# A change to a kernel

A Trainium2 kernel in raw Bass. Each change is traced through the code before it is run; then its result is given, and at the end why.

## The inputs

From the reference program:

~~~python
kernel_name = 'mk_adaln_ffn_d1_seqx_r8_f404a4'
~~~

The reference program's inputs, by name, type and shape:

~~~text
x: float32 [128, 32, 512]
cond_128: float32 [128, 128]
fside_S_0: float32 [32]
L0_cond_weight: float32 [32, 8, 9]
L0_cond_c_weight: float32 [32, 128]
L0_ffn_w_gate: float32 [1376, 512]
L0_ffn_w_up: float32 [1376, 512]
L0_ffn_w_down: float32 [512, 1376]
~~~

## The kernel

This version passes the check below. Parts that the changes do not touch are left out, as marked.

~~~python
from contextlib import ExitStack
import concourse.bass as bass
from concourse import mybir
ALU = mybir.AluOpType
ACT = mybir.ActivationFunctionType
F32 = mybir.dt.float32
BF16 = mybir.dt.bfloat16
I16 = mybir.dt.int16
AX_X = mybir.AxisListType.X
P = 128
QMAX = 127.0
SMALLEST_SCALE = 1e-8
MAGIC = 12582912.0
LOW = 0x4200
PAD = 4
STEP = 8
FIRST = 2
SECOND = 5
def adaln_ffn(nc, x, x_first, x_slabs, cond_ctx_bias, taps, w_gate_up, w_down, out):
    N, C, L = x.shape
    CI = P // (2 * STEP)
    GROUPS = C // CI
    INTER = w_down.shape[1]
    assert N == P and CI == 8 and L == 512
    KT = L // P
    JT = -(-INTER // P)
    TAIL = INTER - (JT - 1) * P
    assert w_gate_up.shape == (JT * P, 2, L)
    SPAN = 512 // CI
    SPANS = L // SPAN
    SLOTS = GROUPS * SPANS
    PAIRS = SPANS // 2
    BLOCKS = (SPAN + 2 * PAD) // STEP
    REACH = STEP + 2 * PAD
    BAND = CI * REACH
    NEW = SPAN // STEP
    SLAB_BLOCKS = PAIRS * NEW + 1
    SLAB = SLAB_BLOCKS * N
    HALVES = (slice(0, P // 2), slice(P // 2, P))
# ... lines 40 to 42 left out
    TPG = CI * P
    TILES = C
    PIECES = ((0, 512), (512, 512), (1024, INTER - 1024))
    NP = len(PIECES)
    LAST_PARTS = ((0, 320), (320, L))
    H_BUFS, SG_BUFS, HQ_BUFS, HQT_BUFS, XO_BUFS, YQ_BUFS, WDQ_BUFS = 3, 2, 2, 6, 4, 4, 2
    LAG = 4
    LATE = 8
    W_SLOTS = 10
    LAST_BY_DVE = 864
    LAST = TILES - 1
    ENDING = TILES - 2
    assert ENDING == 30
    FRONT = 8
    with ExitStack() as ctx:
        def sb(name, shape, dt=F32):
            return ctx.enter_context(nc.sbuf_tensor(name, shape, dt))
        def sem(name):
            return ctx.enter_context(nc.semaphore(name))
        xq_mem = sb("xq_mem", [P, C * KT * N], BF16)
        wgu_t = sb("wgu_t", [P, 2, KT, INTER], BF16)
        wd_t = sb("wd_t", [P, JT, L], BF16)
        wd_scale_row = sb("wd_scale_row", [P, L])
        gu_scale_row = sb("gu_scale_row", [P, 2, INTER])
        sg_mem = sb("sg_mem", [P, SG_BUFS * INTER])
        slab0_taps0 = sb("slab0_taps0", [P, BAND + SLAB])
        slab1 = sb("slab1", [P, SLAB])
        y_mem = sb("y_mem", [P, CI * L])
        h_mem = sb("h_mem", [P, H_BUFS * INTER])
        hq_mem = sb("hq_mem", [P, (HQ_BUFS + HQT_BUFS) * (JT * P // 2) + 2 * L])
        yq_mem = sb("yq_mem", [P, YQ_BUFS * L], BF16)
        xo_mem = sb("xo_mem", [P, XO_BUFS * L])
        band_rest = sb("band_rest", [P, (GROUPS - 1) * BAND])
        ident = sb("ident", [P, P])
        ident_bf = sb("ident_bf", [P, P], BF16)
        small_sb = sb("small_sb", [P, N + 2 * C])
        silu_trial = sb("silu_trial", [P, 1])
        ones = nc.const_aps.tensor(1.0, [P, 512], BF16)
        shift = sb("shift", [P, C])
        gu_max = sb("gu_max", [P, JT, 9])
        gu_scale_mem = sb("gu_scale", [P, JT, 3, 4])
        gu_scale = gu_scale_mem[:, :, 0, 0:2]
        gu_inv = sb("gu_inv", [P, JT, 2])
        d_max = sb("d_max", [P, KT])
        d_scale = sb("d_scale", [P, KT])
        d_inv = sb("d_inv", [P, KT])
        y_part = sb("y_part", [P, 2, CI, SPANS // 2])
        y_max = sb("y_max", [P, 2, CI + 1])
        x_scale_mem = sb("x_scale", [P, GROUPS, 3, 4])
        x_inv = sb("x_inv", [P, GROUPS, CI + 1])
        h_max = sb("h_max", [P, C])
        last_tops = sb("last_tops", [P, 2])
        h_scale = sb("h_scale", [P, C])
        h_inv = sb("h_inv", [P, C])
        slab0 = slab0_taps0[:, BAND:]
        slab_words = [slab0, slab1[:, :]]
        slabs = [words.rearrange("p (b n) -> p b n", n=N) for words in slab_words]
        def pair_blocks(k):
            g, i = divmod(k, PAIRS)
            return slabs[g % 2][:, NEW * i:NEW * i + BLOCKS, :]
        def new_words(k):
            i = k % PAIRS
            return slice(N * (NEW * i + (1 if i else 0)), N * (NEW * i + BLOCKS))
        def x_scale_of(i):
            g, c = divmod(i, CI)
            return x_scale_mem[:, g, c // 3, c % 3:c % 3 + 1]
        def band(g):
            words = band_rest[:, BAND * (g - 1):BAND * g] if g else slab0_taps0[:, 0:BAND]
            return words.rearrange("p (c o) -> p c o", c=CI)
        xq_t = xq_mem[:, :].rearrange("p (g k t) -> p g k t", g=GROUPS, k=KT)
        y_early = xq_mem[:, 2 * CI * KT * N:].bitcast(F32)
        y = [(y_early if g == 1 else y_mem[:, :]).rearrange("p (c l) -> p c l", c=CI) for g in range(GROUPS)]
        yq = yq_mem[:, :].rearrange("p (c l) -> p c l", c=YQ_BUFS)
        W_WORDS = 2 * L
        W_LOW = 6
# ... lines 118 to 121 left out
        def low_half(words):
            return words.bitcast(BF16).rearrange("p (l h) -> p h l", h=2)[:, 0, :]
        W_LAST = hq_mem.shape[1] - INTER
        assert W_LAST >= W_WORDS * 5
        wd_in = [slab0[:, INTER * i:INTER * (i + 1)] for i in range(KT - 1)] + [hq_mem[:, W_LAST:]]
        HQ_WORDS = JT * P // 2
        assert 3 * INTER <= SLAB and WDQ_BUFS * HQ_WORDS <= XO_BUFS * L
# ... lines 129 to 132 left out
        hq_t = [hq_mem[:, b * HQ_WORDS:(b + 1) * HQ_WORDS].bitcast(BF16).rearrange("p (j n) -> p j n", n=P)
                for b in range(HQ_BUFS, HQ_BUFS + HQT_BUFS)]
        last_out = sg[(TILES - 2) % SG_BUFS][:, 0:L]
        down_out = hq_mem[:, (HQ_BUFS + HQT_BUFS) * HQ_WORDS:].rearrange("p (b l) -> p b l", b=2)
        xo = xo_mem[:, :].rearrange("p (c l) -> p c l", c=XO_BUFS)
        assert LATE * L <= SLAB and LATE % XO_BUFS == 0
        xo_late = slab0[:, 0:LATE * L].rearrange("p (c l) -> p c l", c=LATE)
        def xo_of(i):
            return xo[:, i % XO_BUFS, :] if i < TILES - LATE else xo_late[:, i - (TILES - LATE), :]
        banks = [ctx.enter_context(nc.psum_tensor(f"bank{i}", [P, 512], F32)) for i in range(8)]
        gate_bank, up_bank, down_bank = banks[0:2], banks[2:4], banks[4:6]
        xq_bank, w_bank = gate_bank, up_bank
        def conv_bank(q):
            return banks[(6, 7, 4, 5)[q % 4] if q < FRONT or q >= 3 * SPANS else (6, 7)[q % 2]]
        def conv_before(q):
            return q - 2 if FRONT + 2 <= q < 3 * SPANS + 2 else q - 4
        BY_ACT = [2, 4, 5] + list(range(8, 18)) + list(range(19, 32, 2))
        BY_DVE = [q for q in range(SLOTS) if q not in BY_ACT]
        def halves(bank):
            return bank[:, :].bitcast(BF16)
        small_in = sem("small_in")
        first_in = sem("first_in")
        second_in = sem("second_in")
        pair_in = [sem(f"pair_in{k}") for k in range(SLOTS // 2)]
        w_tile_in = [sem(f"w_tile_in{s}") for s in range(W_SLOTS)]
        wd_tile_in = [sem(f"wd_tile_in{o}") for o in range(KT)]
        ident_step = sem("ident_step")
        ctx_done = sem("ctx_done")
# ... lines 161 to 168 left out
        y_max_ready = sem("y_max_ready")
        x_scale_ready = sem("x_scale_ready")
        x_inv_ready = sem("x_inv_ready")
        y_rounded = sem("y_rounded")
        yq_ready = sem("yq_ready")
        yq_turned = [sem(f"yq_turned{b}") for b in range(YQ_BUFS)]
        xq_turned = sem("xq_turned")
        xq_copied = sem("xq_copied")
        gu_max_ready = sem("gu_max_ready")
        gu_scale_ready = sem("gu_scale_ready")
        gu_inv_ready = sem("gu_inv_ready")
        w_rounded = sem("w_rounded")
        w_turned = sem("w_turned")
        w_copied = sem("w_copied")
        d_max_ready = sem("d_max_ready")
        d_scale_ready = sem("d_scale_ready")
        d_inv_ready = sem("d_inv_ready")
        d_rounded = sem("d_rounded")
        wdq_ready = sem("wdq_ready")
        wd_turned = [sem(f"wd_turned{b}") for b in range(WDQ_BUFS)]
        wd_row_turned = sem("wd_row_turned")
        wd_row_copied = sem("wd_row_copied")
        pad_zero = sem("pad_zero")
        gate_done = sem("gate_done")
        up_done = sem("up_done")
        gate_scaled = sem("gate_scaled")
        silu_done = sem("silu_done")
        silu_scaled = sem("silu_scaled")
        h_ready = sem("h_ready")
        h_max_ready = sem("h_max_ready")
        h_scale_ready = sem("h_scale_ready")
        h_inv_ready = sem("h_inv_ready")
        last_h_rounded = sem("last_h_rounded")
        last_hq_ready = sem("last_hq_ready")
        last_tops_ready = sem("last_tops_ready")
        last_but_one_ready = sem("last_but_one_ready")
        last_ready = [sem(f"last_ready{part}") for part in range(2)]
        h_rounded = sem("h_rounded")
        hq_ready = sem("hq_ready")
        hq_turned = [sem(f"hq_turned{b}") for b in range(HQT_BUFS)]
        down_done = sem("down_done")
        down_scaled = sem("down_scaled")
        out_ready = sem("out_ready")
# ... lines 212 to 217 left out
        ROW_PARTS = ((0, 4), (4, 8), (8, JT))
        XQ_USES = [("scales", 0, 0), ("scales", 0, 1), ("tokens", 0, 0), ("scales", 1, 0), ("scales", 1, 1),
                   ("scales", 2, 0), ("scales", 2, 1)]
        XQ_BANKS = [gate_bank[0], gate_bank[1], gate_bank[0], gate_bank[1], up_bank[1], down_bank[1], down_bank[0]]
        W_LATE = 6
        BY_PE = 2
        def use(kind, part, m):
            return XQ_USES.index((kind, part, m))
        def xq_bank_of(n):
            return XQ_BANKS[n]
        def w_bank_of(j):
            return w_bank[j % 2] if j < W_LATE else down_bank[j % 2]
        LOOP = 7
        PAIRS_AT = {7: 9, 9: 10, 11: 11}
        FOURS_AT = {17: 3 * PAIRS, 19: 3 * PAIRS + 2}
        CHANNELS_AT = {7: [10, 11], 8: [12, 13], 9: [14, 15]}
        CHANNELS_AT.update({first + i: [c + 2 * i, c + 2 * i + 1]
                            for first, c in ((13, 2 * CI), (22, 3 * CI)) for i in range(CI // 2)})
        LOADS_AT = {7: 10, 9: 11, 11: 12, 13: 13, 15: 14, 17: 15}
        def spans_at(i, by):
            first = 2 * FOURS_AT.get(i, PAIRS_AT.get(i, 0))
            n = 4 if i in FOURS_AT else 2 if i in PAIRS_AT else 0
            return [q for q in range(first, first + n) if q in by]
        def down_bank_of(i):
            return banks[6 + i % 2] if TILES - 3 <= i < TILES - 1 else down_bank[i % 2]
        def conv_bank_free(engine, q):
            if q in BY_ACT:
                engine.wait_ge(conv_copied, BY_ACT.index(q) + 1)
            else:
                engine.wait_ge(y_ready, BY_DVE.index(q) + 1)
        def y_free(engine, g):
            engine.wait_ge(yq_ready, CI * (1 if g == 2 else 3) - BY_PE)
            engine.wait_ge(xq_turned, use("tokens", 0, 0) + 1)
        def rows(j):
            return P if j < JT - 1 else TAIL
        block = ctx.enter_context(nc.Block())
        @block.sync
        def _(sp):
            def load_first():
                sp.dma_start(slab0_taps0[:, 0:BAND + FIRST * N], x_first).then_inc(first_in, 16)
            def load_third():
                words = slice(SECOND * N, BLOCKS * N)
                sp.dma_start(slab0[:, words], x_slabs[0, :, words]).then_inc(pair_in[0], 16)
            def load_pair(k):
                g, i = divmod(k, PAIRS)
                if i == 0 and g == 2:
                    sp.wait_ge(wdq_ready, KT - 1)
                elif i == 0 and g == 3:
                    sp.wait_ge(conv_done, 2 * SPANS)
                words = new_words(k)
                sp.dma_start(slab_words[g % 2][:, words], x_slabs[g, :, words]).then_inc(pair_in[k], 16)
            def load_taps_of_group_1():
                sp.dma_start(band_rest[:, 0:BAND], taps[:, 0:BAND]).then_inc(taps_1_in, 16)
            def load_other_taps():
                sp.dma_start(band_rest[:, BAND:], taps[:, BAND:]).then_inc(taps_rest_in, 16)
            def load_w(j):
                if j >= W_SLOTS:
                    sp.wait_ge(w_turned, j - W_SLOTS + 1)
                sp.dma_start(w_in[j % W_SLOTS], w_gate_up[P * j:P * (j + 1), :, :])\
                    .then_inc(w_tile_in[j % W_SLOTS], 16)
            def load_w_down(o):
                if o == KT - 1:
                    sp.wait_ge(w_turned, 6)
                else:
                    sp.wait_ge(conv_done, SPANS)
                sp.dma_start(wd_in[o], w_down[P * o:P * (o + 1), :]).then_inc(wd_tile_in[o], 16)
            def turn_w_down(o):
                sp.wait_ge(wdq_ready, o + 1)
                sp.dma_start_transpose(wd_t[:, :, P * o:P * (o + 1)], wdq[o % WDQ_BUFS])\
                    .then_inc(wd_turned[o % WDQ_BUFS], 16)
            def turn_yq(n):
                g, c = divmod(n, CI)
                sp.wait_ge(yq_ready, n - BY_PE + 1)
                sp.dma_start_transpose(xq_t[:, g, :, P * c:P * (c + 1)], yq[:, n % YQ_BUFS, :])\
                    .then_inc(yq_turned[n % YQ_BUFS], 16)
            def load_residual(i):
                if i < XO_BUFS:
                    for b in range(WDQ_BUFS):
                        sp.wait_ge(wd_turned[b], 16 * KT // WDQ_BUFS)
                sp.dma_start(xo[:, i % XO_BUFS, :], x[:, i, :]).then_inc(residual_in[i % XO_BUFS], 16)
            def turn_hq(i):
                sp.wait_ge(hq_ready, i + 1)
                if i == 0:
                    sp.wait_ge(pad_zero, WDQ_BUFS + HQ_BUFS)
                if i == TILES - 1:
                    sp.wait_ge(last_hq_ready, 1)
                if i >= HQT_BUFS:
                    sp.wait_ge(down_done, i - HQT_BUFS + 1)
                sp.dma_start_transpose(hq_t[i % HQT_BUFS], hq[i % HQ_BUFS]).then_inc(hq_turned[i % HQT_BUFS], 16)
            def load_late_residuals():
                sp.wait_ge(conv_done, 3 * SPANS)
                sp.dma_start(xo_late, x[:, TILES - LATE:TILES, :]).then_inc(late_residuals_in, 16)
            def store(i):
                if i < TILES - 2:
                    sp.wait_ge(out_ready, i + 1)
                else:
                    sp.wait_ge(last_but_one_ready, 1)
                sp.dma_start(out[:, i, :], xo_of(i))\
                    .then_inc(stored[i % XO_BUFS] if i < TILES - LATE else late_stored, 16)
            def store_end_of_last():
                cols = slice(*LAST_PARTS[1])
                sp.wait_ge(last_ready[1], 1)
                sp.dma_start(out[:, TILES - 1, cols], xo_of(TILES - 1)[:, cols]).then_inc(late_stored, 16)
            def next_residual(i):
                if XO_BUFS <= i < TILES - LATE:
                    sp.wait_ge(stored[i % XO_BUFS], 16 * (i // XO_BUFS))
                    load_residual(i)
# ... lines 325 to 333 left out
            load_w(2)
            load_w(3)
            load_w(4)
            load_pair(5)
            load_w(5)
            load_w(6)
            load_pair(6)
            load_w(7)
            load_w(8)
            load_w(9)
            load_w(10)
            load_pair(7)
            load_w_down(0)
            load_w_down(1)
            load_w_down(2)
            load_w_down(3)
            load_other_taps()
            turn_yq(2)
            turn_yq(3)
            turn_yq(4)
            turn_w_down(0)
            turn_yq(5)
            turn_yq(6)
            turn_w_down(1)
            turn_w_down(2)
            load_pair(8)
            turn_hq(0)
            turn_w_down(3)
            turn_yq(7)
            turn_hq(1)
            load_pair(9)
            turn_hq(2)
            turn_hq(3)
            load_residual(2)
            load_residual(3)
            load_residual(0)
            turn_hq(4)
            load_residual(1)
            turn_yq(8)
            store(0)
            turn_hq(5)
            next_residual(4)
# ... lines 376 to 395 left out
            for b in range(XO_BUFS):
                sp.wait_ge(stored[b], 16 * ((TILES - LATE) // XO_BUFS))
            sp.wait_ge(late_stored, 16 * (LATE + 1))
        @block.gpsimd
        def _(pool):
            pool.memset(ident[:, :], 0.0).then_inc(ident_step, 1)
            pool.memset(ident_bf[:, :], 0.0).then_inc(ident_step, 1)
            pool.wait_ge(ident_step, 2)
            for m in (ident, ident_bf):
                pool.affine_select(out=m[:, :], in_=m[:, :], compare_op=ALU.not_equal, fill=1.0, base=0,
                                   pattern=[[-1, P]], channel_multiplier=1).then_inc(ident_step, 1)
            def round_w(j):
                r = rows(j)
                pool.wait_ge(gu_inv_ready, j + 1)
                for m in range(2):
                    wj = w_in[j % W_SLOTS][0:r, m, :]
                    last = pool.tensor_scalar(wj, wj, gu_inv[0:r, j, m:m + 1], MAGIC + LOW, ALU.mult, ALU.add)
                last.then_inc(w_rounded, 1)
            def convert_down(o):
                pool.wait_ge(d_rounded, o + 1)
                if o >= WDQ_BUFS:
                    pool.wait_ge(wd_turned[o % WDQ_BUFS], 16 * (o // WDQ_BUFS))
                pool.tensor_scalar(wdq[o % WDQ_BUFS][:, 0:INTER], wd_in[o], -MAGIC, 1.0, ALU.add, ALU.mult)\
                    .then_inc(wdq_ready, 1)
            def convert_y(n):
                g, c = divmod(n, CI)
                pool.wait_ge(y_rounded, n + 1)
                if n >= BY_PE + YQ_BUFS:
                    pool.wait_ge(yq_turned[n % YQ_BUFS], 16 * ((n - BY_PE) // YQ_BUFS))
                pool.tensor_scalar(yq[:, n % YQ_BUFS, :], y[g][:, c, :], -MAGIC, 1.0, ALU.add, ALU.mult)\
                    .then_inc(yq_ready, 1)
            for b in range(WDQ_BUFS):
                pool.memset(wdq[b][:, INTER:JT * P], 0.0).then_inc(pad_zero, 1)
            def shift_span(q):
                g, i = divmod(q, SPANS)
                span = y[g][:, :, SPAN * i:SPAN * (i + 1)]
                pool.wait_ge(shift_ready, 1)
                pool.wait_ge(conv_copied, BY_ACT.index(q) + 1)
                pool.tensor_tensor(span, span, shift[:, CI * g:CI * (g + 1)].unsqueeze(2).broadcast_to([P, CI, SPAN]),
                                   ALU.add).then_inc(y_shifted, 1)
            def scale_silu(i, p):
                at, n = PIECES[p]
                s = sg[i % SG_BUFS][:, at:at + n]
                if i == 0:
                    pool.wait_ge(xq_copied, use("scales", p, 1) + 1)
                pool.wait_ge(silu_done, NP * i + p + 1)
                pool.tensor_tensor(s, s, gu_scale_row[:, 1, at:at + n], ALU.mult).then_inc(silu_scaled, 1)
            def add_residual(i):
                if i < TILES - LATE:
                    pool.wait_ge(residual_in[i % XO_BUFS], 16 * (i // XO_BUFS + 1))
                else:
                    pool.wait_ge(late_residuals_in, 16)
                pool.wait_ge(down_scaled, i + 1)
                pool.tensor_tensor(xo_of(i), xo_of(i), down_out[:, i % 2, :], ALU.add).then_inc(out_ready, 1)
            def add_first_of_last():
                cols = slice(*LAST_PARTS[0])
                pool.wait_ge(last_down_scaled, 1)
                pool.tensor_tensor(xo_of(LAST)[:, cols], xo_of(LAST)[:, cols], last_out[:, cols], ALU.add)\
                    .then_inc(last_ready[0], 1)
            def clear_pads():
                pool.wait_ge(w_turned, JT)
                for b in range(HQ_BUFS):
                    pool.memset(hq[b][:, INTER:JT * P], 0.0).then_inc(pad_zero, 1)
# ... lines 459 to 540 left out
        def _(act):
            words = slice(FIRST * N, SECOND * N)
            act.dma_start(slab0[:, words], x_slabs[0, :, words]).then_inc(second_in, 16)
            act.dma_start(small_sb[:, :], cond_ctx_bias).then_inc(small_in, 16)
            act.activation(silu_trial[:, :], ones[:, 0:1], ACT.Silu)
            def copy_span(q):
                g, i = divmod(q, SPANS)
                if g >= 2 and q == min(p for p in BY_ACT if p // SPANS == g):
                    y_free(act, g)
                act.wait_ge(conv_done, q + 1)
                act.activation(y[g][:, :, SPAN * i:SPAN * (i + 1)],
                               conv_bank(q)[:, :].rearrange("p (c l) -> p c l", c=CI), ACT.Copy).then_inc(conv_copied, 1)
            def round_y(n):
                g, c = divmod(n, CI)
                yc = y[g][:, c, :]
                act.wait_ge(x_inv_ready, g + 1)
                act.activation(yc, yc, ACT.Copy, bias=MAGIC + (LOW if n < BY_PE else 0), scale=x_inv[:, g, c:c + 1])\
                    .then_inc(y_rounded, 1)
            def round_down(o):
                act.wait_ge(d_inv_ready, o + 1)
                act.activation(wd_in[o], wd_in[o], ACT.Copy, bias=MAGIC, scale=d_inv[:, o:o + 1])\
                    .then_inc(d_rounded, 1)
            def copy_gate_up(j):
                r = rows(j)
                act.wait_ge(w_turned, j + 1)
                src = w_bank_of(j)[:, :].bitcast(I16).rearrange("p (m k r) -> p m k r", m=2, k=KT)
                act.activation(wgu_t[:, :, :, P * j:P * j + r].rearrange("p m k r -> p (m k) r"),
                               src[:, :, :, 0:r].rearrange("p m k r -> p (m k) r"), ACT.Copy, bias=-float(LOW))\
                    .then_inc(w_copied, 1)
            def copy_xq(n):
                kind, part, m = XQ_USES[n]
                act.wait_ge(xq_turned, n + 1)
                bank = xq_bank_of(n)
                if kind == "scales":
                    first, last = P * ROW_PARTS[part][0], min(P * ROW_PARTS[part][1], INTER)
                    act.activation(gu_scale_row[:, m, first:last], bank[:, 0:last - first], ACT.Copy).then_inc(xq_copied, 1)
                else:
                    act.activation(xq_t[:, 0, :, 2 * P * m:2 * P * (m + 1)],
                                   bank[:, :].bitcast(I16).rearrange("p (k t) -> p k t", k=KT), ACT.Copy,
                                   bias=-float(LOW)).then_inc(xq_copied, 1)
            def copy_down_row():
                act.wait_ge(wd_row_turned, 1)
                act.activation(wd_scale_row[:, :], down_bank[1][:, :], ACT.Copy).then_inc(wd_row_copied, 1)
            def silu(i, p):
                at, n = PIECES[p]
                s = sg[i % SG_BUFS][:, at:at + n]
                act.wait_ge(gate_scaled, NP * i + p + 1)
                act.activation(s, s, ACT.Silu, scale=x_scale_of(i)).then_inc(silu_done, 1)
            def round_h(i):
                hi = h[i % H_BUFS][:, LAST_BY_DVE if i == TILES - 1 else 0:]
                act.wait_ge(h_inv_ready, i + 1)
                act.activation(hi, hi, ACT.Copy, bias=MAGIC, scale=h_inv[:, i:i + 1]).then_inc(h_rounded, 1)
            def convert_h(i):
                act.wait_ge(h_rounded, i + 1)
                if i >= HQ_BUFS:
                    act.wait_ge(hq_turned[(i - HQ_BUFS) % HQT_BUFS], 16 * ((i - HQ_BUFS) // HQT_BUFS + 1))
                first = LAST_BY_DVE if i == TILES - 1 else 0
                act.activation(hq[i % HQ_BUFS][:, first:INTER], h[i % H_BUFS][:, first:], ACT.Copy, bias=-MAGIC)\
                    .then_inc(hq_ready, 1)
            copy_span(2)
            copy_span(4)
            copy_span(5)
            copy_span(8)
# ... lines 604 to 620 left out
            copy_span(12)
            copy_span(13)
            copy_gate_up(6)
            copy_gate_up(7)
            copy_xq(3)
            copy_xq(4)
            copy_gate_up(8)
            copy_gate_up(9)
            copy_gate_up(10)
            silu(0, 0)
            copy_xq(5)
            copy_xq(6)
            silu(0, 1)
            round_y(5)
            silu(0, 2)
            silu(1, 0)
            round_down(0)
            round_down(1)
            silu(1, 1)
            silu(1, 2)
            silu(2, 0)
            silu(2, 1)
            round_down(2)
            silu(2, 2)
            silu(3, 0)
            round_y(6)
            silu(3, 1)
            copy_span(14)
            copy_span(15)
            round_h(0)
            convert_h(0)
            silu(3, 2)
            silu(4, 0)
            silu(4, 1)
            round_down(3)
            silu(4, 2)
            silu(5, 0)
            round_y(7)
            silu(5, 1)
            round_h(1)
            convert_h(1)
            round_h(2)
            round_h(3)
            copy_down_row()
            convert_h(2)
            convert_h(3)
            copy_span(16)
            copy_span(17)
            round_h(4)
            silu(5, 2)
            silu(6, 0)
            silu(6, 1)
            convert_h(4)
            silu(6, 2)
            round_h(5)
            convert_h(5)
            round_y(8)
            round_y(9)
            for i in range(LOOP, ENDING):
                silu(i, 0)
                silu(i, 1)
                round_h(i - 1)
                for q in spans_at(i, BY_ACT):
                    copy_span(q)
# ... lines 685 to 700 left out
            cols = slice(*LAST_PARTS[0])
            act.wait_ge(last_ready[0], 1)
            act.dma_start(out[:, TILES - 1, cols], xo_of(TILES - 1)[:, cols]).then_inc(late_stored, 16)
        @block.vector
        def _(dve):
            def scale_of(top, scale, top_ready, scale_ready, n):
                dve.wait_ge(top_ready, n)
                dve.tensor_scalar(scale, top, 1.0 / QMAX, SMALLEST_SCALE, ALU.mult, ALU.max).then_inc(scale_ready, 1)
            def inverse_of(scale, inv, scale_ready, inv_ready, n):
                dve.wait_ge(scale_ready, n)
                dve.reciprocal(inv, scale).then_inc(inv_ready, 1)
            def weights_top(j):
                r = rows(j)
                dve.wait_ge(w_tile_in[j % W_SLOTS], 16 * (j // W_SLOTS + 1))
                dve.tensor_reduce(gu_max[0:r, j, 0:2], w_in[j % W_SLOTS][0:r, :, :], AX_X, ALU.max,
                                  apply_absolute_value=True).then_inc(gu_max_ready, 1)
            def weights_scale(j, n):
                for k in range(j, j + n):
                    r = rows(k)
                    dve.wait_ge(gu_max_ready, k + 1)
                    dve.tensor_scalar(gu_scale_mem[0:r, k, :, 0:3], gu_max[0:r, k, :], 1.0 / QMAX, SMALLEST_SCALE,
                                      ALU.mult, ALU.max).then_inc(gu_scale_ready, 1)
            def weights_inverse(j, n):
                r = rows(j)
                dve.wait_ge(gu_scale_ready, j + n)
                dve.reciprocal(gu_inv[0:r, j:j + n, :], gu_scale[0:r, j:j + n, :]).then_inc(gu_inv_ready, n)
            def down_top(o):
                dve.wait_ge(wd_tile_in[o], 16)
                dve.tensor_reduce(d_max[:, o:o + 1], wd_in[o], AX_X, ALU.max,
                                  apply_absolute_value=True).then_inc(d_max_ready, 1)
            def down_scale(o):
                scale_of(d_max[:, o:o + 1], d_scale[:, o:o + 1], d_max_ready, d_scale_ready, o + 1)
            def down_inverse(o):
                inverse_of(d_scale[:, o:o + 1], d_inv[:, o:o + 1], d_scale_ready, d_inv_ready, o + 1)
            def make_shift():
                dve.wait_ge(small_in, 16)
                dve.wait_ge(ctx_done, 1)
                dve.tensor_tensor(shift[:, :], xq_bank[0][:, 0:C], small_sb[:, N + C:N + 2 * C],
                                  ALU.add).then_inc(shift_ready, 1)
            def add_shift(q):
                g, i = divmod(q, SPANS)
                if g >= 2 and q == min(p for p in BY_DVE if p // SPANS == g):
                    y_free(dve, g)
                dve.wait_ge(shift_ready, 1)
                dve.wait_ge(conv_done, q + 1)
                dve.tensor_tensor(y[g][:, :, SPAN * i:SPAN * (i + 1)],
                                  conv_bank(q)[:, :].rearrange("p (c l) -> p c l", c=CI),
                                  shift[:, CI * g:CI * (g + 1)].unsqueeze(2).broadcast_to([P, CI, SPAN]),
                                  ALU.add).then_inc(y_ready, 1)
            def fold_y(q):
                g, i = divmod(q, SPANS)
                for p in (q - 1, q):
                    if p in BY_ACT:
                        dve.wait_ge(y_shifted, BY_ACT.index(p) + 1)
                    else:
                        dve.wait_ge(y_ready, BY_DVE.index(p) + 1)
                dve.tensor_reduce(y_part[:, g % 2, :, i // 2:i // 2 + 1], y[g][:, :, SPAN * (i - 1):SPAN * (i + 1)],
                                  AX_X, ALU.max, apply_absolute_value=True).then_inc(y_part_ready, 1)
            def group_top(g):
                dve.wait_ge(y_part_ready, SPANS // 2 * (g + 1))
                dve.tensor_reduce(y_max[:, g % 2, 0:CI], y_part[:, g % 2, :, :], AX_X, ALU.max).then_inc(y_max_ready, 1)
            def group_scale(g):
                scale_of(y_max[:, g % 2, :], x_scale_mem[:, g, :, 0:3], y_max_ready, x_scale_ready, g + 1)
            def group_inverse(g):
                inverse_of(x_scale_mem[:, g, :, 0:3], x_inv[:, g, :], x_scale_ready, x_inv_ready, g + 1)
            def scale_gate(i, p):
                at, n = PIECES[p]
                if i == 0:
                    dve.wait_ge(xq_copied, use("scales", p, 1) + 1)
                if i >= SG_BUFS:
                    dve.wait_ge(h_ready, NP * (i - SG_BUFS) + p + 1)
                dve.wait_ge(gate_done, NP * i + p + 1)
                dve.tensor_tensor(sg[i % SG_BUFS][:, at:at + n], gate_bank[(NP * i + p) % 2][:, 0:n], gu_scale_row[:, 0, at:at + n],
                                  ALU.mult).then_inc(gate_scaled, 1)
            def multiply_up(i, p):
                at, n = PIECES[p]
                if i >= H_BUFS:
                    dve.wait_ge(hq_ready, i - H_BUFS + 1)
                else:
                    dve.wait_ge(w_turned, W_LOW + (INTER * i + at + n - 1) // W_WORDS + 1)
                dve.wait_ge(up_done, NP * i + p + 1)
                dve.wait_ge(silu_scaled, NP * i + p + 1)
                dve.scalar_tensor_tensor(h[i % H_BUFS][:, at:at + n], up_bank[(NP * i + p) % 2][:, 0:n], x_scale_of(i),
                                         sg[i % SG_BUFS][:, at:at + n], ALU.mult, ALU.mult).then_inc(h_ready, 1)
            def token_top(i):
                dve.wait_ge(h_ready, NP * (i + 1))
                dve.tensor_reduce(h_max[:, i:i + 1], h[i % H_BUFS], AX_X, ALU.max, apply_absolute_value=True)\
                    .then_inc(h_max_ready, 1)
            def last_top(part, first, end):
                dve.wait_ge(h_ready, NP * LAST + end)
                at, to = PIECES[first][0], sum(PIECES[end - 1])
                dve.tensor_reduce(last_tops[:, part:part + 1], h[LAST % H_BUFS][:, at:to], AX_X, ALU.max,
                                  apply_absolute_value=True).then_inc(last_tops_ready, 1)
            def join_last_tops():
                dve.wait_ge(last_tops_ready, 2)
                dve.tensor_reduce(h_max[:, LAST:TILES], last_tops[:, :], AX_X, ALU.max).then_inc(h_max_ready, 1)
            def token_scale(i):
                scale_of(h_max[:, i:i + 1], h_scale[:, i:i + 1], h_max_ready, h_scale_ready, i + 1)
            def token_inverse(i):
                inverse_of(h_scale[:, i:i + 1], h_inv[:, i:i + 1], h_scale_ready, h_inv_ready, i + 1)
            def token_scales(i):
                token_top(i)
                token_scale(i)
                token_inverse(i)
            def scale_down(i):
                if i == 0:
                    dve.wait_ge(wd_row_copied, 1)
                if i >= 2:
                    dve.wait_ge(out_ready, i - 1)
                dve.wait_ge(down_done, i + 1)
                dve.scalar_tensor_tensor(down_out[:, i % 2, :], down_bank_of(i)[:, :], h_scale[:, i:i + 1],
                                         wd_scale_row[:, :], ALU.mult, ALU.mult).then_inc(down_scaled, 1)
            def group_scales(g):
                group_top(g)
                group_scale(g)
                group_inverse(g)
            def last_round():
                hi = h[LAST % H_BUFS][:, 0:LAST_BY_DVE]
                dve.wait_ge(h_inv_ready, TILES)
                dve.tensor_scalar(hi, hi, h_inv[:, LAST:TILES], MAGIC, ALU.mult, ALU.add).then_inc(last_h_rounded, 1)
            def last_convert():
                dve.wait_ge(hq_turned[(LAST - HQ_BUFS) % HQT_BUFS], 16 * ((LAST - HQ_BUFS) // HQT_BUFS + 1))
                dve.wait_ge(last_h_rounded, 1)
                dve.tensor_scalar(hq[LAST % HQ_BUFS][:, 0:LAST_BY_DVE], h[LAST % H_BUFS][:, 0:LAST_BY_DVE], -MAGIC, 1.0,
                                  ALU.add, ALU.mult).then_inc(last_hq_ready, 1)
            def finish_last_but_one():
                i = TILES - 2
                dve.wait_ge(late_residuals_in, 16)
                dve.wait_ge(down_scaled, i + 1)
                dve.tensor_tensor(xo_of(i), xo_of(i), down_out[:, i % 2, :], ALU.add).then_inc(last_but_one_ready, 1)
            def scale_last(part):
                cols = slice(*LAST_PARTS[part])
                dve.wait_ge(last_down_done, part + 1)
                dve.scalar_tensor_tensor(last_out[:, cols], gate_bank[part][:, 0:cols.stop - cols.start],
                                         h_scale[:, LAST:TILES], wd_scale_row[:, cols], ALU.mult, ALU.mult)\
                    .then_inc(last_down_scaled, 1)
            def add_last_part():
                cols = slice(*LAST_PARTS[1])
                dve.wait_ge(last_down_scaled, 2)
                dve.tensor_tensor(xo_of(LAST)[:, cols], xo_of(LAST)[:, cols], last_out[:, cols], ALU.add)\
                    .then_inc(last_ready[1], 1)
# ... lines 842 to 1020 left out
        def _(pe):
            def conv_pair(k):
# ... lines 1023 to 1027 left out
                if k == PAIRS:
                    pe.wait_ge(taps_1_in, 16)
                elif k == 2 * PAIRS:
                    pe.wait_ge(taps_rest_in, 16)
                if k >= 2:
# ... lines 1033 to 1037 left out
                for b in range(BLOCKS):
# ... lines 1039 to 1044 left out
                    for q, half in zip((2 * k, 2 * k + 1), HALVES):
                        out_span = conv_bank(q)[:, :].rearrange("p (c l) -> p c l", c=CI)
                        last = pe.matmul(out_span[:, :, lo:hi], pair_blocks(k)[half, b, :],
                                         band(g)[half, :, lo - at:hi - at],
                                         start=(b == 0), stop=(b == BLOCKS - 1), skip_group_check=True)
                        if b == BLOCKS - 1:
                            last.then_inc(conv_done, 1)
            def turn_gate_up(j):
                r = rows(j)
                pe.wait_ge(w_rounded, j + 1)
                if W_LATE <= j < W_LATE + 2:
                    conv_bank_free(pe, FRONT - 2 + j - W_LATE)
                elif j >= 2:
                    pe.wait_ge(w_copied, j - 1)
                dst = halves(w_bank_of(j)).rearrange("p (m k r) -> p m k r", m=2, k=KT)
                for m in range(2):
                    for k in range(KT):
                        last = pe.transpose(dst[:, m, k, 0:r], low_half(w_in[j % W_SLOTS][0:r, m, P * k:P * (k + 1)]),
                                            ident_bf[0:r, 0:r])
                last.then_inc(w_turned, 1)
            def spread(bank, column, n):
                for t in range(n):
                    last = pe.transpose(bank[:, P * t:P * (t + 1)], column(t).broadcast_to([P, P]), ident[:, :])
                return last
            def turn_xq(n):
                kind, part, m = XQ_USES[n]
                if n >= use("scales", 2, 0):
                    pe.wait_ge(w_copied, JT - 1 + n - use("scales", 2, 0))
                elif xq_bank_of(n) is up_bank[1]:
                    pe.wait_ge(w_copied, W_LATE)
                elif n >= 2:
                    pe.wait_ge(xq_copied, n - 1)
                elif n == 0:
                    pe.wait_ge(shift_ready, 1)
                bank = xq_bank_of(n)
                if kind == "scales":
                    first, last = ROW_PARTS[part]
                    pe.wait_ge(gu_scale_ready, last)
                    for j in range(first, last):
                        r = rows(j)
                        turned = pe.transpose(bank[:, P * (j - first):P * (j - first) + r],
                                              gu_scale[0:r, j, m:m + 1].broadcast_to([r, P]), ident[0:r, 0:r])
                    turned.then_inc(xq_turned, 1)
                else:
                    pe.wait_ge(y_rounded, BY_PE)
                    dst = halves(bank).rearrange("p (k c n) -> p k c n", k=KT, c=2)
                    for k in range(KT):
                        for c in range(2):
                            last = pe.transpose(dst[:, k, c, :], low_half(y[0][:, c, P * k:P * (k + 1)]),
                                                ident_bf[:, :])
                    last.then_inc(xq_turned, 1)
            def turn_down_row():
                pe.wait_ge(d_scale_ready, KT)
                pe.wait_ge(xq_copied, use("scales", 2, 0) + 1)
                spread(down_bank[1], lambda t: d_scale[:, t:t + 1], KT).then_inc(wd_row_turned, 1)
            def run_empty(bank, n, width=P):
                for _ in range(n):
                    pe.matmul(bank[:, 0:width], ones[:, 0:P], ones[:, 0:width], start=True, stop=True)
            def multiply_ctx():
                pe.wait_ge(small_in, 16)
                pe.matmul(xq_bank[0][:, 0:C], small_sb[:, 0:N], small_sb[:, N:N + C], start=True, stop=True)\
                    .then_inc(ctx_done, 1)
            def gate_or_up(i, m, p):
                bank, done, free = ((gate_bank, gate_done, gate_scaled), (up_bank, up_done, h_ready))[m]
                at, cols = PIECES[p]
                n = NP * i + p
                if n >= 2:
                    pe.wait_ge(free, n - 1)
                elif m:
                    pe.wait_ge(w_copied, W_LATE - 1 + n)
                    if n == 1:
                        pe.wait_ge(xq_copied, use("scales", 1, 1) + 1)
                else:
                    pe.wait_ge(xq_copied, use(("tokens", "scales")[n], n, 0) + 1)
                if i < BY_PE:
                    pe.wait_ge(xq_copied, use("tokens", 0, 0) + 1)
                    pe.wait_ge(w_copied, ROW_PARTS[p][1])
                elif p == 0:
                    pe.wait_ge(yq_turned[i % YQ_BUFS], 16 * ((i - BY_PE) // YQ_BUFS + 1))
                g, c = divmod(i, CI)
                for k in range(KT):
                    last = pe.matmul(bank[n % 2][:, 0:cols], xq_t[:, g, k, P * c:P * (c + 1)],
                                     wgu_t[:, m, k, at:at + cols], start=(k == 0), stop=(k == KT - 1))
                last.then_inc(done, 1)
            def down(i):
                pe.wait_ge(hq_turned[i % HQT_BUFS], 16 * (i // HQT_BUFS + 1))
                if i == 0:
                    for b in range(WDQ_BUFS):
                        pe.wait_ge(wd_turned[b], 16 * KT // WDQ_BUFS)
                    pe.wait_ge(xq_copied, use("scales", 2, 1) + 1)
                elif i == 1:
                    pe.wait_ge(wd_row_copied, 1)
                elif i < TILES - 3:
                    pe.wait_ge(down_scaled, i - 1)
                for tile, first in FOURS_AT.items():
                    if i + LAG in (tile, tile + 1):
                        conv_bank_free(pe, 2 * first + 2 + i % 2)
                if TILES - 3 <= i:
                    conv_bank_free(pe, SLOTS - 4 + i % 2)
                for j in range(JT):
                    r = rows(j)
                    last = pe.matmul(down_bank_of(i)[:, :], hq_t[i % HQT_BUFS][0:r, j, :], wd_t[0:r, j, :],
                                     start=(j == 0), stop=(j == JT - 1))
                last.then_inc(down_done, 1)
            def down_last(part):
                i = TILES - 1
                at, to = LAST_PARTS[part]
                if part == 0:
                    pe.wait_ge(hq_turned[i % HQT_BUFS], 16 * (i // HQT_BUFS + 1))
                    pe.wait_ge(gate_scaled, NP * TILES)
                for j in range(JT):
                    r = rows(j)
                    last = pe.matmul(gate_bank[part][:, 0:to - at], hq_t[i % HQT_BUFS][0:r, j, :],
                                     wd_t[0:r, j, at:to], start=(j == 0), stop=(j == JT - 1))
                last.then_inc(last_down_done, 1)
            run_empty(conv_bank(3), 7, 512)
            pe.wait_ge(ident_step, 4)
# ... lines 1162 to 1177 left out
            turn_xq(2)
            conv_pair(6)
            turn_gate_up(4)
            turn_gate_up(5)
            gate_or_up(0, 0, 0)
            gate_or_up(0, 1, 0)
            turn_xq(3)
            turn_xq(4)
            turn_gate_up(6)
            turn_gate_up(7)
            conv_pair(7)
            turn_gate_up(8)
            turn_gate_up(9)
            gate_or_up(0, 0, 1)
            turn_gate_up(10)
            gate_or_up(0, 1, 1)
            turn_xq(5)
            turn_xq(6)
            gate_or_up(0, 0, 2)
            gate_or_up(1, 0, 0)
            turn_down_row()
            gate_or_up(1, 0, 1)
            gate_or_up(1, 0, 2)
            gate_or_up(0, 1, 2)
            gate_or_up(1, 1, 0)
            gate_or_up(2, 0, 0)
            gate_or_up(2, 0, 1)
            gate_or_up(1, 1, 1)
            gate_or_up(2, 0, 2)
            gate_or_up(3, 0, 0)
            gate_or_up(1, 1, 2)
            gate_or_up(3, 0, 1)
            gate_or_up(3, 0, 2)
            gate_or_up(2, 1, 0)
            gate_or_up(2, 1, 1)
            gate_or_up(4, 0, 0)
            gate_or_up(2, 1, 2)
            gate_or_up(4, 0, 1)
            gate_or_up(4, 0, 2)
            gate_or_up(3, 1, 0)
            gate_or_up(3, 1, 1)
# ... lines 1219 to 1273 left out
def kernel(x, cond_128, fside_S_0, L0_cond_weight, L0_cond_c_weight, L0_ffn_w_gate, L0_ffn_w_up, L0_ffn_w_down):
# ... lines 1275 to 1295 left out
    arrays = {
# ... lines 1297 to 1299 left out
        "cond_ctx_bias": np.concatenate((np.asarray(cond_128).T, np.asarray(L0_cond_c_weight).T,
                                         np.broadcast_to(np.asarray(fside_S_0), (128, c))), axis=1),
        "taps": np.ascontiguousarray(taps[:, 1:].reshape(128, -1)),
        "w_gate_up": np.concatenate((w_gate_up, np.zeros((-len(w_gate_up) % 128, 2, length), w_gate_up.dtype))),
# ... lines 1304 to 1306 left out
    args = [nc.dram_tensor(n, a.shape, mybir.dt.from_np(a.dtype), kind="ExternalInput").ap() for n, a in arrays.items()]
    out = nc.dram_tensor("out", arrays["x"].shape, F32, kind="ExternalOutput").ap()
    adaln_ffn(nc, *args, out)
    r = run_bass_kernel_spmd(nc, [arrays], core_ids=[0])
    return r.results[0]["out"]
~~~

## The check

Each version is built for the chip and then run in the instruction-level simulator with its race detector on. The run must end, and the outputs must be finite and agree with the reference within bounds. A version can fail by a data race, a semaphore race, a deadlock, NaN or inf, wrong values, a read of memory that it has not written, or a refusal by the build. The simulator fills memory that was never written with NaN and refuses most reads of bytes that still belong to an earlier tile. The race detector takes semaphore waits and drains, with what follows from them, as order. Queue order serves between TensorE's matmuls and transposes, except in the row-tile case below; on another engine it does not order a compute instruction's write after an earlier compute instruction's read, whatever the distance. It also counts as data races, when nothing orders them, two engines on one PSUM bank and 32-partition quadrant, reads included; two matmuls from different row tiles of one tiling mode into one bank and quadrant; and two Pool instructions in which different Q7 cores both read or both write the same 16 partitions, the cores being counted from each operand's start partition. A wait on an engine's compute instruction covers its earlier compute instructions. Most reads of SBUF or PSUM bytes last written under another tensor's name are refused, padding included.

## Change 1, to the kernel above

~~~diff
--- before.py
+++ after.py
@@ -77,6 +77,7 @@
         ident_bf = sb("ident_bf", [P, P], BF16)
         small_sb = sb("small_sb", [P, N + 2 * C])
         silu_trial = sb("silu_trial", [P, 1])
+        wd_scale_turned = sb("wd_scale_turned", [KT, P])
         ones = nc.const_aps.tensor(1.0, [P, 512], BF16)
         shift = sb("shift", [P, C])
         gu_max = sb("gu_max", [P, JT, 9])
@@ -188,6 +189,7 @@
         wd_turned = [sem(f"wd_turned{b}") for b in range(WDQ_BUFS)]
         wd_row_turned = sem("wd_row_turned")
         wd_row_copied = sem("wd_row_copied")
+        wd_row_in = sem("wd_row_in")
         pad_zero = sem("pad_zero")
         gate_done = sem("gate_done")
         up_done = sem("up_done")
@@ -285,6 +287,10 @@
                 sp.wait_ge(wdq_ready, o + 1)
                 sp.dma_start_transpose(wd_t[:, :, P * o:P * (o + 1)], wdq[o % WDQ_BUFS])\
                     .then_inc(wd_turned[o % WDQ_BUFS], 16)
+            def spread_down_row():
+                sp.wait_ge(wd_row_copied, 1)
+                row = wd_scale_turned[:, :].unsqueeze(0).broadcast_to([P, KT, P])
+                sp.dma_start(wd_scale_row[:, :].rearrange("p (t q) -> p t q", t=KT), row).then_inc(wd_row_in, 16)
             def turn_yq(n):
                 g, c = divmod(n, CI)
                 sp.wait_ge(yq_ready, n - BY_PE + 1)
@@ -352,6 +358,7 @@
             turn_yq(3)
             turn_yq(4)
             turn_w_down(0)
+            spread_down_row()
             turn_yq(5)
             turn_yq(6)
             turn_w_down(1)
@@ -580,7 +587,7 @@
                                    bias=-float(LOW)).then_inc(xq_copied, 1)
             def copy_down_row():
                 act.wait_ge(wd_row_turned, 1)
-                act.activation(wd_scale_row[:, :], down_bank[1][:, :], ACT.Copy).then_inc(wd_row_copied, 1)
+                act.activation(wd_scale_turned[:, :], down_bank[1][0:KT, 0:P], ACT.Copy).then_inc(wd_row_copied, 1)
             def silu(i, p):
                 at, n = PIECES[p]
                 s = sg[i % SG_BUFS][:, at:at + n]
@@ -638,6 +645,7 @@
             round_down(1)
             silu(1, 1)
             silu(1, 2)
+            copy_down_row()
             silu(2, 0)
             silu(2, 1)
             round_down(2)
@@ -661,7 +669,6 @@
             convert_h(1)
             round_h(2)
             round_h(3)
-            copy_down_row()
             convert_h(2)
             convert_h(3)
             copy_span(16)
@@ -804,7 +811,7 @@
                 token_inverse(i)
             def scale_down(i):
                 if i == 0:
-                    dve.wait_ge(wd_row_copied, 1)
+                    dve.wait_ge(wd_row_in, 16)
                 if i >= 2:
                     dve.wait_ge(out_ready, i - 1)
                 dve.wait_ge(down_done, i + 1)
@@ -1062,10 +1069,6 @@
                         last = pe.transpose(dst[:, m, k, 0:r], low_half(w_in[j % W_SLOTS][0:r, m, P * k:P * (k + 1)]),
                                             ident_bf[0:r, 0:r])
                 last.then_inc(w_turned, 1)
-            def spread(bank, column, n):
-                for t in range(n):
-                    last = pe.transpose(bank[:, P * t:P * (t + 1)], column(t).broadcast_to([P, P]), ident[:, :])
-                return last
             def turn_xq(n):
                 kind, part, m = XQ_USES[n]
                 if n >= use("scales", 2, 0):
@@ -1096,7 +1099,7 @@
             def turn_down_row():
                 pe.wait_ge(d_scale_ready, KT)
                 pe.wait_ge(xq_copied, use("scales", 2, 0) + 1)
-                spread(down_bank[1], lambda t: d_scale[:, t:t + 1], KT).then_inc(wd_row_turned, 1)
+                pe.transpose(down_bank[1][0:KT, 0:P], d_scale[:, :], ident[:, :]).then_inc(wd_row_turned, 1)
             def run_empty(bank, n, width=P):
                 for _ in range(n):
                     pe.matmul(bank[:, 0:width], ones[:, 0:P], ones[:, 0:width], start=True, stop=True)
~~~

### Trace

**Step 1. The hunks in order.**
- `wd_scale_turned`, a new F32 SBUF tensor `[KT, P]` = [4, 128], is allocated just before `shift`.
- `wd_row_in` is a new semaphore.
- `spread_down_row` on SP waits `wd_row_copied` ≥ 1, then DMAs `wd_scale_turned` into `wd_scale_row` and adds 16 to `wd_row_in`.
- The SP call sits between `turn_w_down(0)` and `turn_yq(5)`.
- `copy_down_row` now copies `down_bank[1][0:KT, 0:P]` (banks[5]) to `wd_scale_turned`.
- Its ACT call moves from after `round_h(3)` to after `silu(1, 2)`.
- `scale_down(0)` waits `wd_row_in` ≥ 16 in place of `wd_row_copied`.
- `spread` is removed. `turn_down_row` is one transpose of `d_scale` [128, 4] into [4, 128].

**Step 2. Space.** The new tensor reserves 512 bytes per partition. With INTER near 1365 (JT = 11) the printed tensors sum to about 201,000 bytes, and the largest INTER with JT = 11 adds about 2 KB. The usable space is about 208 KiB, so the space fits.

**Step 3. The new transpose.** Is it legal? The stationary operand is `d_scale[:, :]`, K = 128 and M = 4. The moving operand is `ident[:, :]`, F32 with N = 128. The output is 4 partitions by 512 bytes, within one bank, and F32 in gives F32 out. Row t of the result is column t of `d_scale`, so element [t, p] is the scale of output column 128t + p. `pe.wait_ge(d_scale_ready, KT)` covers all four columns. `ident` was finished before `pe.wait_ge(ident_step, 4)`. The values and the operand rules hold.

**Step 4. Bank 5 around it.** `XQ_USES` index 5 is ("scales", 2, 0), in `down_bank[1]`. `turn_down_row` waits `xq_copied` ≥ 6, so `copy_xq(5)` has read the bank. `turn_xq(5)` had waited `w_copied` ≥ 10, which covers tile 9, the last odd late tile. The next TensorE user shown is `down(1)`, which still has `pe.wait_ge(wd_row_copied, 1)`. That line closes the bank question for the shorter ACT read as well.

**Step 5. Can ACT stall at the moved copy?** `silu(1, 2)` waits `gate_scaled` ≥ 6, which needs `gate_or_up(1, 0, 2)`. PE runs `turn_down_row()` before `gate_or_up(1, 0, 1)`, so the transpose is already issued ahead of the matmul that `silu(1, 2)` depends on. `copy_down_row` then adds no cycle on ACT.

**Step 6. Can SP stall for ever at `spread_down_row`?** SP now holds back `turn_yq(5)`, `turn_yq(6)`, `turn_w_down(1)` and everything after them until `wd_row_copied` is 1. Which steps before the copy could need those?
- Tokens 0 and 1 are turned by PE; tokens 2 to 4 by `turn_yq(2)` to `turn_yq(4)`, ahead of the wait.
- `convert_y(6)`, `(7)` and `(8)` wait for `turn_yq(2)`, `(3)` and `(4)`.
- `convert_down(2)` waits `wd_turned[0]` ≥ 16, raised by `turn_w_down(0)`, also ahead.
- `convert_down(3)` waits `wd_turned[1]` ≥ 16, from `turn_w_down(1)`, behind. It also needs `round_down(3)`, which ACT reaches after `silu(4, 1)`, later than the copy. The Pool and DVE call orders are partly left out. In-order counters put `scale_gate(1, 2)` before any token-5 gate or up work, and `silu_scaled` for tile 0 needs nothing from token 5.

The printed lines show no cycle.

**Step 7. Semaphores and readers of the row.** `wd_row_in` has one increment, 16, from one DMA, and its wait asks for 16. `scale_down(0)` takes that wait on DVE; later `scale_down` and `scale_last` follow on the same queue, so the wait covers them. `wd_scale_row` now has only the DMA as writer. The DMA reads `wd_scale_turned` after the ACT increment. The ordering is closed.

**Step 8. The address of the broadcast source.** `wd_scale_turned[:, :]` has dim 0 stepping partitions, 4 of them, and dim 1 stepping 128 elements. `.unsqueeze(0).broadcast_to([P, KT, P])` puts a step-0 dim of 128 in front. The pattern becomes [0, 128], [one row, 4], [1, 128], so the partition step stands in dim 1, a non-leading dim of an SBUF operand.

The Trainium skill page "DMA: Bandwidth & Descriptors" states that an SBUF-side DMA pattern whose non-leading dim steps whole partitions builds and runs but mis-addresses. The partition is taken from dim 0 alone, and later steps are applied inside that partition's row. The exemption named there is a destination walked through a shape register. This operand is a source with a plain pattern.

**Step 9. What bytes that reads.** Dim 0 has step 0, so every destination partition reads source partition 0. For t = 0 the read takes floats 0 to 127 of partition 0, which is row 0 and correct. For t = 1 it starts 128 floats on, past the end of the 128-float row. If the allocations lie back to back, that is `shift` (32 floats) and then 96 floats of `gu_max`. For t = 2 it is the last 3 floats of `gu_max` (11 × 9 = 99), then 125 of `gu_scale_mem`. For t = 3 it is the rest of `gu_scale_mem`, then `gu_inv`, `d_max`, `d_scale`, `d_inv`, `y_part` and their followers.

Rows 1 to 3 of `wd_scale_turned` are never fetched. Three quarters of `wd_scale_row` would hold other tensors' values. The same skill page says an SBUF-side pattern running past its tensor does not wrap to the next partition.

**Step 10. How the fault would show.** Under the check, the read leaves its tensor: an out-of-bounds access, or a read of bytes written under other names, perhaps some never written. If instead the values were let through, `scale_down` would multiply by wrong scales for columns 128 to 511. A reading that follows the flat pattern into partitions 1 to 3 would give the intended row, and the printed lines do not say which reading the simulator takes.

**Step 11. Weighing.** Ordering, bank reuse and queue progress close on printed waits. The one fault is the source pattern of `spread_down_row`, met on every schedule before `scale_down(0)`. The forecast is an out-of-bounds or foreign read there, with wrong values or a build refusal next, and a pass if the simulator takes the pattern flat.

Verdict before the run: it reads memory that it has not written, or goes out of bounds (chance of passing: 35 in 100).

### Result

The version was refused by the build.

~~~text
ValueError: Cannot broadcast partition dimension for SBTensorHandle or PSumTensorHandle
  line 1312, in kernel: adaln_ffn(nc, *args, out)
  line 256, in adaln_ffn: @block.sync
  line 361, in _: spread_down_row()
  line 292, in spread_down_row: row = wd_scale_turned[:, :].unsqueeze(0).broadcast_to([P, KT, P])
~~~

## Trying a fix

Step 8 found the operand: line 292's `broadcast_to([P, KT, P])` repeats the SBUF tensor `wd_scale_turned`, and the message refuses that partition broadcast. A repair needs a source without partitions: `spread_down_row` can store the four rows to DRAM, wait, then load them broadcast, keeping the single transpose.

~~~diff
--- before.py
+++ after.py
@@ -79,4 +79,5 @@
         silu_trial = sb("silu_trial", [P, 1])
         wd_scale_turned = sb("wd_scale_turned", [KT, P])
+        wd_scale_dram = nc.dram_tensor("wd_scale_dram", [KT, P], F32, kind="Internal").ap()
         ones = nc.const_aps.tensor(1.0, [P, 512], BF16)
         shift = sb("shift", [P, C])
@@ -290,5 +291,7 @@
             def spread_down_row():
                 sp.wait_ge(wd_row_copied, 1)
-                row = wd_scale_turned[:, :].unsqueeze(0).broadcast_to([P, KT, P])
+                sp.dma_start(wd_scale_dram, wd_scale_turned[:, :]).then_inc(wd_row_in, 16)
+                sp.wait_ge(wd_row_in, 16)
+                row = wd_scale_dram.unsqueeze(0).broadcast_to([P, KT, P])
                 sp.dma_start(wd_scale_row[:, :].rearrange("p (t q) -> p t q", t=KT), row).then_inc(wd_row_in, 16)
             def turn_yq(n):
@@ -812,5 +815,5 @@
             def scale_down(i):
                 if i == 0:
-                    dve.wait_ge(wd_row_in, 16)
+                    dve.wait_ge(wd_row_in, 32)
                 if i >= 2:
                     dve.wait_ge(out_ready, i - 1)
~~~

The broadcast now repeats a DRAM source, which the message does not name, and each of the four rows comes from its own partition in the store. SP issues the load only after `wd_row_in` reaches 16; the load raises it to 32, the count `scale_down(0)` now awaits. No SBUF or semaphore is added. The remaining risks are the internal DRAM tensor's declaration and an SP stall hidden in left-out lines; both look smaller than the chance of a pass. Chance of passing: 82 in 100.

The patched version passed the check.

The run confirms that the build accepts the DRAM source and that the two transfers, counted to 16 and 32 on `wd_row_in`, are ordered well enough for the check; the patched version was not run on a chip. The patch cures the fault: the single transpose and the moved copy stay. It gives up the direct SBUF-to-SBUF transfer, and SP now also stands at `sp.wait_ge(wd_row_in, 16)` before `turn_yq(5)`. The try's sentence that a repair needs a source without partitions is too strict: the transposes of `spread` fill all 128 partitions from SBUF without broadcasting a partition dim, though returning to them would give up the single transpose.

## Why change 1 failed

The builder's rule decides the case: the partition dim of an SBUF or PSUM tensor cannot be broadcast. It applies while SP's program is traced, before the `dma_start` that would use the source is created.

Before the change, `spread` protected these lines. Its `column(t).broadcast_to([P, P])` widened a [128, 1] column along the free dim, and the transposes through `ident` put the scales on all 128 partitions. A DRAM source has no partition dim.

On a chip. The build refuses this version, so no program exists and nothing reaches a chip.

The trace in hindsight. Step 8 quoted the right line and saw that the added leading dim moved the partition step to dim 1. It then assumed that `broadcast_to([P, KT, P])` returns such a pattern. The skill page's "builds and runs" speaks of patterns whose non-leading dims step whole partitions; step 8 carried it over to a broadcast call that the builder had still to accept.

Comparing the call with `column(t).broadcast_to([P, P])` and the `unsqueeze(2)` of `shift` would have shown that these SBUF broadcasts leave dim 0 alone. They gave no precedent for the new call, so a build refusal deserved more weight.

Step 9's addresses belong to a program that was never built. Step 10 did not name a refusal by the build, and step 11 ranked it behind the out-of-bounds read. Both left open a pass if the simulator took the pattern flat, but the refusal comes before any reading of the pattern matters. Step 11 also said that queue progress closes on printed waits, which is more than step 6 had shown: parts of the Pool and DVE orders are left out.

Steps 3 and 4, on the transpose and bank 5, hold in the patched version. The count of 16 in step 7 does not carry over: two transfers now raise `wd_row_in`, and `scale_down(0)` waits for 32.

To carry over. When a change replicates an SBUF or PSUM tensor across partitions by `broadcast_to`, check first whether the builder accepts a broadcast of the partition dim at all. Only then work out which bytes the pattern would address.
